# Main stage of the second GNN layer: when the transposed-h operands for the next chunk are mixed, split and rounded on Pool, ScalarE and VectorE

A Trainium2 kernel in raw Bass, reviewed for correctness before it was run.

## The reference

~~~python
import numpy as np
import jax
import jax.numpy as jnp
def _softmax(x, axis=-1):
    return jax.nn.softmax(x, axis=axis)
def _gelu(x):
    return jax.nn.gelu(x, approximate=True)
def _silu(x):
    return jax.nn.silu(x)
def _sigmoid(x):
    return jax.nn.sigmoid(x)
def _layernorm(x, axis=-1, eps=1e-05):
    m = jnp.mean(x, axis=axis, keepdims=True)
    v = jnp.var(x, axis=axis, keepdims=True)
    return (x - m) / jnp.sqrt(v + eps)
def _scatter_add(tgt, idx, src, axis=0):
    return tgt.at[idx].add(src)
def _segment_sum(src, seg, n):
    return jax.ops.segment_sum(src, seg, n)
kernel_name = 'mk_gnn_preln_d2_gnn_r32_520514'
def setup_inputs(seed: int=0):
    np.random.seed(seed)
    _w = jnp.asarray
    def _rec_inputs():
        import jax
        import jax.numpy as jnp
        _gk = jax.random.key(seed)
        x = -0.0003713 + 1 * jax.random.normal(jax.random.fold_in(_gk, 1), (50000, 256), jnp.float32)
        src = jax.random.randint(jax.random.fold_in(_gk, 2), (25000,), 0, 50000, jnp.int32)
        dst = jax.random.randint(jax.random.fold_in(_gk, 3), (25000,), 0, 50000, jnp.int32)
        _o = jnp.argsort(dst, stable=True)
        src = src[_o]
        dst = dst[_o]
        edge_weight = jax.random.uniform(jax.random.fold_in(_gk, 13), (25000,), jnp.float32, 0.0, 0.0312499)
        return (x, src, dst, edge_weight)
    x, src, dst, edge_weight = _rec_inputs()
    def _L0_gnn_setup():
        import jax, jax.numpy as jnp
        import numpy as np
        N = 50000
        E = 50000
        D_IN = 256
        D_OUT = 256
        key = jax.random.key(seed)
        k1, k2, k3, k4, k5 = jax.random.split(key, 5)
        x = jax.random.normal(k1, (N, D_IN), dtype=jnp.float32)
        stdv = 1.0 / np.sqrt(D_IN)
        W = jax.random.normal(k2, (D_OUT, D_IN), dtype=jnp.float32) * stdv
        edge_row = jax.random.randint(k3, (E,), 0, N, dtype=jnp.int32)
        edge_col = jax.random.randint(k4, (E,), 0, N, dtype=jnp.int32)
        edge_val = jax.random.uniform(k5, (E,), dtype=jnp.float32) / 32.0
        return {'x': x, 'W': W, 'edge_row': edge_row, 'edge_col': edge_col, 'edge_val': edge_val}
    _L0_gnn_all = _L0_gnn_setup()
    _L0_gnn_in = {k: v for k, v in _L0_gnn_all.items() if k in ('W',)}
    del _L0_gnn_all
    def _L1_gnn_setup():
        import jax, jax.numpy as jnp
        import numpy as np
        N_NODES = 3125
        N_EDGES = 10000
        D_IN, D_HID, D_OUT = (256, 1024, 256)
        BN_EPS = 1e-05
        key = jax.random.key(seed)
        ks = jax.random.split(key, 6)
        x = jax.random.normal(ks[0], (N_NODES, D_IN), dtype=jnp.float32)
        edge_index = jax.random.randint(ks[1], (2, N_EDGES), 0, N_NODES, dtype=jnp.int64)
        W1 = jax.random.normal(ks[2], (D_IN, D_HID), dtype=jnp.float32) * (1.0 / np.sqrt(D_IN))
        b1 = jnp.zeros((D_HID,), dtype=jnp.float32)
        gamma = jnp.ones((D_HID,), dtype=jnp.float32)
        beta = jnp.zeros((D_HID,), dtype=jnp.float32)
        W2 = jax.random.normal(ks[3], (D_HID, D_OUT), dtype=jnp.float32) * (1.0 / np.sqrt(D_HID))
        b2 = jnp.zeros((D_OUT,), dtype=jnp.float32)
        return {'x': x, 'edge_index': edge_index, 'W1': W1, 'b1': b1, 'gamma': gamma, 'beta': beta, 'W2': W2, 'b2': b2}
    _L1_gnn_all = _L1_gnn_setup()
    _L1_gnn_in = {k: v for k, v in _L1_gnn_all.items() if k in ('W1', 'b1', 'gamma', 'beta', 'W2', 'b2')}
    del _L1_gnn_all
    return {'x': x, 'src': src, 'dst': dst, 'edge_weight': edge_weight, 'L0_gnn_W': _L0_gnn_in['W'], 'L1_gnn_W1': _L1_gnn_in['W1'], 'L1_gnn_b1': _L1_gnn_in['b1'], 'L1_gnn_gamma': _L1_gnn_in['gamma'], 'L1_gnn_beta': _L1_gnn_in['beta'], 'L1_gnn_W2': _L1_gnn_in['W2'], 'L1_gnn_b2': _L1_gnn_in['b2']}
def reference(x, src, dst, edge_weight, L0_gnn_W, L1_gnn_W1, L1_gnn_b1, L1_gnn_gamma, L1_gnn_beta, L1_gnn_W2, L1_gnn_b2):
    import jax
    import jax.numpy as jnp
    def _L0_gnn_ref(x, W, edge_row, edge_col, edge_val):
        import jax, jax.numpy as jnp
        import numpy as np
        N = 50000
        E = 50000
        D_IN = 256
        D_OUT = 256
        support = jnp.einsum('ni,oi->no', x, W)
        msgs = support[edge_col] * edge_val[:, None]
        output = jax.ops.segment_sum(msgs, edge_row, num_segments=N)
        return output
    def _L1_gnn_ref(x, edge_index, W1, b1, gamma, beta, W2, b2):
        import jax, jax.numpy as jnp
        import numpy as np
        N_NODES = 3125
        N_EDGES = 10000
        D_IN, D_HID, D_OUT = (256, 1024, 256)
        BN_EPS = 1e-05
        src, dst = (edge_index[0], edge_index[1])
        agg = jax.ops.segment_sum(x[src], dst, num_segments=x.shape[0])
        h = agg + x
        h1 = h @ W1 + b1
        mean = jnp.mean(h1, axis=0)
        var = jnp.mean(jnp.square(h1 - mean), axis=0)
        h1 = (h1 - mean) * jax.lax.rsqrt(var + BN_EPS) * gamma + beta
        h1 = jax.nn.relu(h1)
        out = jax.nn.relu(h1 @ W2 + b2)
        return out
    edge_index = jnp.stack([src, dst])
    h = jnp.maximum(_layernorm(x, axis=-1), 0.0)
    x = x + _L0_gnn_ref(h, L0_gnn_W, src, dst, edge_weight)
    h = jnp.maximum(_layernorm(x, axis=-1), 0.0)
    x = x + _L1_gnn_ref(h, edge_index, L1_gnn_W1, L1_gnn_b1, L1_gnn_gamma, L1_gnn_beta, L1_gnn_W2, L1_gnn_b2)
    return x
_drawn_inputs = setup_inputs
def setup_inputs(seed=0):
    import zlib
    import numpy as np
    out = dict(_drawn_inputs(seed))
    spreads = {'L1_gnn_b1': (0.0, 0.8),
     'L1_gnn_gamma': (1.0, 0.2),
     'L1_gnn_beta': (0.0, 0.1),
     'L1_gnn_b2': (0.0, 0.1)}
    factors = {'edge_weight': 8.0, 'L0_gnn_W': 5.058}
    for name, (base, spread) in spreads.items():
        noise = np.random.default_rng([zlib.crc32(name.encode()), seed]).standard_normal(out[name].shape)
        drawn = base * np.exp(spread * noise) if base else spread * noise
        out[name] = jnp.asarray(drawn.astype(out[name].dtype))
    for name, factor in factors.items():
        out[name] = (out[name] * factor).astype(out[name].dtype)
    return out
~~~

## The kernel before

This version passed the check below.

Parts that the change does not touch are left out, as marked.

~~~python
def gnn_program(nc, x, src, dst, edge_weight, W, W1, b1, gamma, beta, W2, b2, out):
    from contextlib import ExitStack
    import concourse.bass as bass
    from concourse import mybir
    F32, F32R, I32 = mybir.dt.float32, mybir.dt.float32r, mybir.dt.int32
    ALU = mybir.AluOpType
    ACT = mybir.ActivationFunctionType
    P = 128
    N, D = x.shape
    E = src.shape[0]
    HID = W1.shape[1]
    KB = D // P
    MB = HID // P
    EPS = 1e-5
    QUAD = 4
    COLS = -(-E // (P * QUAD)) * QUAD
    GROUPS = COLS // QUAD
    FULL_EDGE_ROWS = E // COLS
    LAST_EDGES = E - FULL_EDGE_ROWS * COLS
    assert FULL_EDGE_ROWS == P - 1
    EVEN_ROWS = FULL_EDGE_ROWS // 16 * 16
    LOAD_PARTS = 16 * 3
    DUMP_ROWS = P * QUAD
    AHEAD = 4
    RING = (27, 8)
    LEAD = (29, 8)
    SPREAD = GROUPS - 4
    ROWS = 4
    CHUNK = P * ROWS
    FULL_CHUNKS = N // CHUNK
    TAIL_NODES = N - FULL_CHUNKS * CHUNK
    TAIL_ROWS = 3
    TAIL_P = TAIL_NODES // TAIL_ROWS
    assert TAIL_P * TAIL_ROWS == TAIL_NODES and TAIL_P <= P and TAIL_P % 16 == 0
    CHUNKS = FULL_CHUNKS + 1
    assert CHUNKS == 2 * GROUPS
    ZERO_PIECES = 40
    ZERO_LEN = N * D // ZERO_PIECES // P
    assert ZERO_PIECES * P * ZERO_LEN == N * D and ZERO_LEN >= DUMP_ROWS * D // P and ZERO_PIECES + AHEAD + 1 <= GROUPS
    COPY_PIECES = 10
    COPY_PARTS = 2500
    assert N * D % (COPY_PIECES * COPY_PARTS) == 0
    x1_table = nc.dram_tensor("x1_table", (N + DUMP_ROWS, D), F32, kind="Internal").ap()
    agg_table = nc.dram_tensor("agg_table", (N + DUMP_ROWS, D), F32, kind="Internal").ap()
    hT_table = nc.dram_tensor("hT_table", (2, D, CHUNK), F32, kind="Internal").ap()
# ... lines 46 to 49 left out
    with ExitStack() as ctx:
        def sb(name, shape, dt=F32):
            return ctx.enter_context(nc.sbuf_tensor(name, shape, dt))
        def sem(name):
            return ctx.enter_context(nc.semaphore(name))
# ... lines 55 to 95 left out
        SLOT = QUAD * D
        LOADS = 4
        with ExitStack() as edge_stage:
            def edge_sb(name, shape, dt=F32):
                return edge_stage.enter_context(nc.sbuf_tensor(name, shape, dt))
# ... lines 101 to 104 left out
        BOTH_LAYERS = (RING[1] + 5) * SLOT + 2 * QUAD * QUAD * P + 2 * QUAD * P
        ring = [carve(edge_tiles, s * SLOT, QUAD, D)[0] for s in range(RING[1])]
        ring += [carve(edge_ring, s * SLOT, QUAD, D)[0] for s in range(RING[0] - RING[1])]
        EDGE_AT = RING[1] * SLOT
# ... lines 109 to 118 left out
        SQUARE = 32
        BANDS = P // SQUARE
        CB = D // SQUARE
        HALF = CHUNK // 2
        PAIRS = MB // 2
        A11, A12, A22, S1, S2, S3, S4 = range(7)
        B11, B22, B21, T1, T2, T3, T4 = range(7)
        WEIGHT_PARTS, H_PARTS = 7, 7
        HT_SIZE = H_PARTS * HALF
# ... lines 128 to 163 left out
        ps_a = ctx.enter_context(nc.psum_tensor("ps_a", [P, 4, 512], F32))
        ps_b = ctx.enter_context(nc.psum_tensor("ps_b", [P, 4, 512], F32))
# ... lines 166 to 250 left out
        hid_hi_ready = sem("hid_hi_ready")
        hid_lo_ready = sem("hid_lo_ready")
        down_half = sem("down_half")
        down_done = sem("down_done")
        down_read = sem("down_read")
# ... lines 256 to 259 left out
        class Turn:
# ... lines 261 to 274 left out
            def below(self, end):
                return self.per > 0 or 0 <= self.base < end
        def turns(eng, total, head, tail, step, loop=None, per=AHEAD):
            for t in range(head):
                step(Turn(0, 0, t))
# ... lines 280 to 291 left out
        MAIN_PASSES = (CHUNKS - 1 - 3) // LOADS
        def shape_of(n):
            return (TAIL_P, TAIL_ROWS) if isinstance(n, int) and n == CHUNKS - 1 else (P, ROWS)
        def has(n, ahead):
            return not isinstance(n, int) or n + ahead < CHUNKS
        def is_first(n):
            return isinstance(n, int) and n == 0
        def following(n, s, k):
# ... lines 300 to 326 left out
        def halves(j):
            return range(0, 2), range(2, j)
        def main_schedule(eng, step, loop=None):
            step(0, 0, 0)
            def body(i):
# ... lines 332 to 354 left out
        def _(sp):
# ... lines 356 to 427 left out
            def store(n, s, k):
                sp.wait_ge(out_ready, n + 1)
                for rows, parts, bands in band_rows(out, n):
                    sp.dma_start(rows, out_sb[s % 2][parts, bands, :]).then_inc(out_stored[s % 2], 16)
                if has(n, 3):
                    load_hT(n + 3, s + 3)
                if has(n, 2):
                    load_x1_out(n + 2, s)
                if has(n, 6):
                    sp.wait_ge(h_ready, n + 5)
                    load_main(n + 6, s + 6)
                if has(n, 4):
                    store_turned(n + 4, s)
                sp.wait_ge(out_stored[s % 2], 16 * ROWS * turn_of(s, k) + moved_rows(n))
# ... lines 442 to 463 left out
            STORE_PASSES = (CHUNKS - 1 - 6 - 1) // LOADS
# ... lines 465 to 470 left out
        def _(pool):
# ... lines 472 to 478 left out
            pool.memset(zeros[:, :], 0.0).then_inc(consts_ready, 1)
            pool.memset(node_moments[:, :, :, :], 1.0)
            pool.memset(eps_col[:, :], EPS)
            pool.memset(ident[:, :], 0.0)
            pool.memset(ones[:, :], 1.0).then_inc(consts_ready, 1)
            pool.wait_ge(consts_ready, 2)
            pool.affine_select(out=ident[:, :], in_=ident[:, :], compare_op=ALU.not_equal, fill=1.0,
                               base=0, pattern=[[-1, P]], channel_multiplier=1)
            pool.affine_select(out=before[:, :], in_=ones[:, :], compare_op=ALU.is_gt, fill=0.0,
                               base=0, pattern=[[1, P]], channel_multiplier=-1).then_inc(consts_ready, 1)
            for l in layers:
                pool.sem_inc(l.retired, AHEAD)
            def gather(l, op):
                g, a = op // QUAD, op % QUAD
                if a == 0 and g >= l.ring:
                    pool.wait_ge(l.normed_ready, g - l.ring + 1)
                    pool.sem_inc(pool_gate, 1)
                pool.indirect_dma_start(ring[g % l.ring][:, a, :], None, l.gather_from,
                                        bass.IndirectOffsetOnAxis(ap=l.gather_ids[:, op:op + 1], axis=0)
                                        ).then_inc(l.gathered[g % l.ring], 16)
            def wait_message(l, t):
                pool.wait_ge(l.scatter_ready, t + 3)
                pool.wait_ge(l.message_ready, t + 3)
            def scatter(l, t):
                for a in range(QUAD):
                    pool.indirect_dma_start(l.scatter_to,
                                            bass.IndirectOffsetOnAxis(ap=scatter_now[t % AHEAD][:, a:a + 1], axis=0),
                                            message[t % 2][:, a, :], None, compute_op=ALU.add
                                            ).then_inc(l.scattered[t % 2], 16)
            def gathers_before(l, t):
                return QUAD * l.lead + min(t, SPREAD) * QUAD * (GROUPS - l.lead) // SPREAD
            pool.wait_ge(ids_blank, 3)
            pool.wait_ge(dst_loaded, LOAD_PARTS)
            for l in layers:
                if l.n == 1:
                    pool.wait_ge(src_loaded, LOAD_PARTS)
                for op in range(QUAD * l.lead):
                    gather(l, op)
                if l.n == 0:
                    for s in range(2):
                        pool.wait_ge(x1_copied[s], 16 * COPY_PIECES // 2)
                    pool.wait_ge(dump_zeroed, 32)
                else:
                    pool.wait_ge(agg_zeroed, 16 * ZERO_PIECES)
                wait_message(l, 0)
                pool.sem_inc(pool_gate, 1)
                for t in range(GROUPS):
                    scatter(l, t)
                    if t < GROUPS - 1:
                        for op in range(gathers_before(l, t), gathers_before(l, t + 1)):
                            gather(l, op)
                        wait_message(l, t + 1)
                    pool.wait_ge(l.scattered[t % 2], (t // 2 + 1) * (16 * QUAD))
                    pool.sem_inc(l.retired, 1)
            def mix_h(n, after=None):
                half = width(n) // 2
                b12, b11, b22, b21 = (hT_f[:, q * half:(q + 1) * half] for q in range(4))
                t1, t2, t3, t4 = (t_f[:, q * half:(q + 1) * half] for q in range(4))
                pool.wait_ge(hT_loaded, 16 * n + 16)
                if after is not None:
                    pool.wait_ge(hid_lo_ready, MB * after + 2)
                    if not is_first(after):
                        pool.wait_ge(down_half, after)
                if not is_first(n):
                    pool.wait_ge(hT_lo_ready, 2 * n)
                pool.tensor_tensor(t1, b12, b11, ALU.subtract).then_inc(t1_ready, 1)
                pool.tensor_tensor(t3, b22, b12, ALU.subtract)
                pool.wait_ge(t1_ready, n + 1)
                pool.tensor_tensor(t2, b22, t1, ALU.subtract).then_inc(t2_ready, 1)
                pool.wait_ge(t2_ready, n + 1)
                pool.tensor_tensor(t4, b21, t2, ALU.subtract).then_inc(t_ready, 1)
            def main(n, s, k):
                if has(n, 1):
                    mix_h(n + 1, after=n)
                if has(n, 4):
                    pick_norm(n + 4, s % 2)
            def pick_norm(c, s):
                pool.tensor_copy(norm_now[s][:, 0, :], node_rstd[:, bass.ds(c, 1), :].rearrange("p c j -> p (c j)"))
                pool.tensor_copy(norm_now[s][:, 1, :], node_shift[:, bass.ds(c, 1), :].rearrange("p c j -> p (c j)")).then_inc(norm_picked, 1)
            def gram_norm(t):
                s, (p, j) = t.slot(2), shape_of(t.n)
                r = j - 1
                pool.wait_ge(norm_picked, t.n + 1)
                pool.wait_ge(gram_x_loaded[t.slot(LOADS)], t.use(LOADS) * 16 + 16)
                pool.wait_ge(gram_h, t.n + LOADS - 1)
                pool.sem_inc(pool_gate, 1)
                pool.tensor_scalar(relu_ln[s][0:p, r, :], x1_in[t.slot(LOADS)][0:p, r, :], norm_now[s][0:p, 0, r:r + 1],
                                   norm_now[s][0:p, 1, r:r + 1], ALU.mult, ALU.add).then_inc(gram_last_row, 1)
            turns(pool, CHUNKS, 0, 4, gram_norm)
            pool.wait_ge(gram_used, CHUNKS + 2)
            pool.wait_ge(norm_picked, CHUNKS + 2)
            pool.wait_ge(ln_ready, 1)
            pick_norm(2, 0)
            mix_h(0)
            pool.wait_ge(ln_ready, 2)
            pick_norm(3, 1)
            main_schedule(pool, main)
        @block.scalar
        def _(act):
            def load_edges(tile, ids, loaded):
                for p0, p1, cols in ((0, EVEN_ROWS, COLS), (EVEN_ROWS, FULL_EDGE_ROWS, COLS), (FULL_EDGE_ROWS, P, LAST_EDGES)):
                    act.dma_start(tile[p0:p1, 0:cols], ids[p0 * COLS:p0 * COLS + (p1 - p0) * cols].rearrange(
                        "(p c) -> p c", c=cols)).then_inc(loaded, 16)
            act.wait_ge(ids_blank, 1)
            load_edges(gather_ids[1], dst, dst_loaded)
            act.wait_ge(ids_blank, 2)
            load_edges(target_ids[0], src, info_loaded)
            load_edges(weights, edge_weight, info_loaded)
            act.dma_start(w_rows[:, :, :], W.rearrange("(b p) i -> p b i", p=P)).then_inc(w_loaded, 16)
            act.wait_ge(ids_blank, 3)
            load_edges(target_ids[1], dst, info_loaded)
            load_edges(gather_ids[0], src, src_loaded)
            act.wait_ge(wT_done, 1)
            act.activation(wT_hi[:, :, :].rearrange("p k o -> p (k o)"), ps_a[:, 0, 0:KB * D], ACT.Copy).then_inc(wT_ready, 1)
            for l in layers:
                act.sem_inc(l.message_ready, 2)
                act.sem_inc(l.targets_ready, 1)
            act.wait_ge(consts_ready, 2)
            def take_targets(l, t):
                s = t.slot(2)
                act.wait_ge(l.targets_spread, t.n + 1)
                act.wait_ge(l.same_ready, t.n + 1)
                act.activation(targets_sb[s], ps_a[:, 0, :], ACT.Copy).then_inc(l.targets_ready, 1)
            def std(l, t):
                s = t.slot(2)
                act.wait_ge(l.moments_ready, t.n + 1)
                act.activation(row_std[s][:, :], row_moments[s][:, :, 1], ACT.Sqrt, bias=eps_col[:, :]).then_inc(l.std_ready, 1)
            def norm(l, t):
# ... lines 607 to 677 left out
            def prepare(n, s, k, half):
                p, j = shape_of(n)
                if half == 0:
                    act.wait_ge(norm_picked, CHUNKS + n + 1)
                    act.wait_ge(main_loaded[s % 2], 32 * turn_of(s, k) + 32)
                    if not is_first(n):
                        act.wait_ge(h_ready, n)
                for r in halves(j)[half]:
# ... lines 686 to 691 left out
            act.wait_ge(gram_used, CHUNKS + 2)
            act.activation(gram0[:, :], ps_a[:, 0, :], ACT.Copy)
            act.activation(gram1[:, :], ps_a[:, 1, 0:D + P], ACT.Copy).then_inc(bn_act, 1)
            def take_hT(n, s):
                half = width(n) // 2
                act.wait_ge(hT_loaded, 16 * n + 16)
                act.activation(hT_hi[s % 2][:, 0:T1 * half], hT_f[:, half:4 * half], ACT.Copy).then_inc(hT_hi_ready, 1)
            def take_mixed(n, s):
                half = width(n) // 2
                act.wait_ge(t_ready, n + 1)
                act.activation(hT_hi[s % 2][:, T1 * half:H_PARTS * half], t_f[:, 0:4 * half], ACT.Copy).then_inc(hT_hi_ready, 1)
            prepare(1, 1, 0, 0)
            prepare(1, 1, 0, 1)
            take_hT(0, 0)
            take_mixed(0, 0)
            act.wait_ge(bn_pe, 4)
            act.activation(bn_std[:, :], ps_b[:, 1, 0:MB], ACT.Sqrt, bias=eps_col[:, :]).then_inc(bn_act, 1)
            def relu_hidden(n, m):
                w = width(n)
                i, lower = m // 2, m % 2
                act.wait_ge(up_done, MB * n + m + 1)
                if not lower:
                    act.wait_ge(u3_read, PAIRS * n + i + 1)
                if m >= 2 or not is_first(n):
                    act.wait_ge(hid_lo_ready, MB * n + m - 1)
                from_ps = quarters(i)[:, 1:3, 0:w // 2] if lower else quarters(i)[:, 0:4:3, 0:w // 2]
                act.activation(hid[m % 2][:, 0:w].rearrange("p (v x) -> p v x", v=2), from_ps, ACT.Relu,
                               scale=bn_scale[:, m:m + 1], bias=bn_bias[:, m:m + 1]).then_inc(hid_ready, 1)
            def hidden_high(n, m):
                w = width(n)
                if m >= 4 or not is_first(n):
                    act.wait_ge(down_done, MB * n + m - 3)
                act.wait_ge(hid_ready, MB * n + m + 1)
                act.activation(hid_hi[m % 4][:, 0:w], hid[m % 2][:, 0:w], ACT.Copy).then_inc(hid_hi_ready, 1)
            def take_p1_p5(n, i):
                half = width(n) // 2
                act.wait_ge(p1_p5_done, PAIRS * n + i + 1)
                act.activation(quarters(i)[:, 2, 0:half], quarters(i)[:, 0, 0:half], ACT.Copy)
                act.activation(p5_sb[i % 2][:, 0:half], quarters(i)[:, 1, 0:half], ACT.Copy).then_inc(p1_p5_taken, 1)
            def main(n, s, k):
                first = is_first(n)
                if not first:
                    relu_hidden(n - 1, 6)
                take_p1_p5(n, 0)
                if first:
                    prepare(*after_next(n, s, k), 0)
                    prepare(*after_next(n, s, k), 1)
                if not first:
                    hidden_high(n - 1, 6)
                    relu_hidden(n - 1, 7)
                if not first and has(n, 3):
                    prepare(*third_next(n, s, k), 0)
                if not first:
                    hidden_high(n - 1, 7)
                if has(n, 1):
                    take_hT(n + 1, s + 1)
                take_p1_p5(n, 1)
                relu_hidden(n, 0)
                hidden_high(n, 0)
                relu_hidden(n, 1)
                hidden_high(n, 1)
                relu_hidden(n, 2)
                take_p1_p5(n, 2)
                hidden_high(n, 2)
                relu_hidden(n, 3)
                hidden_high(n, 3)
                take_p1_p5(n, 3)
                relu_hidden(n, 4)
                if has(n, 1):
                    take_mixed(n + 1, s + 1)
                if first:
                    prepare(*third_next(n, s, k), 0)
                if has(n, 3):
                    prepare(*third_next(n, s, k), 1)
                hidden_high(n, 4)
                relu_hidden(n, 5)
                hidden_high(n, 5)
            act.wait_ge(bn_ready, 1)
            main_schedule(act, main)
            for m in (6, 7):
                relu_hidden(CHUNKS - 1, m)
                hidden_high(CHUNKS - 1, m)
        @block.vector
        def _(dve):
            class Chain:
                def __init__(self):
                    self.before, self.n = 0, 0
                def then(self, ins):
                    self.n += 1
                    ins.then_inc(dve_step, 1)
                    return self.n
                def wait(self, number=None):
                    dve.wait_ge(dve_step, self.before + (self.n if number is None else number))
            chain = Chain()
            def looped(count, per, body):
                start = chain.before + chain.n
                with dve.Fori(0, count) as i:
                    chain.before, chain.n = i * per + start, 0
                    body(i)
                    assert chain.n == per, chain.n
                chain.before, chain.n = start + count * per, 0
            dve.wait_ge(ids_blank, 3)
            dve.wait_ge(info_loaded, 3 * LOAD_PARTS)
            for n in range(2):
                view = lambda t: t[:, :].rearrange("p (g a) -> p g a", a=QUAD)
                chain.then(dve.tensor_copy(edge_info[n][:, :, 0:QUAD], view(target_ids[n])))
                chain.then(dve.tensor_copy(edge_info[n][:, :, QUAD:2 * QUAD], view(weights)))
                chain.then(dve.tensor_copy(edge_info[n][:, :, 2 * QUAD:3 * QUAD], view(dump_ids)))
                chain.wait()
                dve.tensor_tensor(edge_info[n][:, :, 2 * QUAD:3 * QUAD], edge_info[n][:, :, 2 * QUAD:3 * QUAD],
                                  edge_info[n][:, :, 0:QUAD], ALU.subtract).then_inc(info_built, 1)
            dve.wait_ge(info_built, 2)
            def pick_info(l, t):
                if t.n_above(1):
                    dve.wait_ge(l.scatter_ready, t.n + -1)
                dve.tensor_copy(info_now[t.slot(AHEAD)][:, :],
                                l.info[:, bass.ds(t.n, 1), :].rearrange("p g i -> p (g i)")).then_inc(l.info_ready, 1)
            def row_statistics(l, t):
                dve.wait_ge(l.gathered[t.slot(l.ring)], (t.use(l.ring) + 1) * (16 * QUAD))
                for a in range(QUAD):
# ... lines 812 to 830 left out
            def compare(l, t):
# ... lines 832 to 836 left out
                for a in range(QUAD):
                    ins = dve.tensor_scalar(same[s][:, a, :], targets_sb[s], info[:, a:a + 1], None, ALU.is_equal)
                ins.then_inc(l.same_ready, 1)
            def compare_before(l, t):
# ... lines 841 to 933 left out
            EDGE = 3
            NODE = 4
            for l in layers:
# ... lines 937 to 943 left out
                SPLIT_AT = 8
# ... lines 945 to 1009 left out
            pick_norm(1, 1)
            def hT_low(n, s, mixed):
                half = width(n) // 2
                blocks = slice(T1 * half, H_PARTS * half) if mixed else slice(0, T1 * half)
# ... lines 1014 to 1017 left out
            def add_agg(n, s, k):
                p, j = shape_of(n)
                dve.wait_ge(ln_ready, n + 1)
                dve.wait_ge(main_loaded[s % 2], 32 * turn_of(s, k) + 32)
                if not is_first(n):
                    dve.wait_ge(turned_ready, n)
                by_square = h[0].rearrange("p j d -> p (j d)").rearrange("p (c j e) -> p j c e", c=CB, e=SQUARE)
# ... lines 1025 to 1027 left out
            def turn_squares(n):
                dve.wait_ge(h_ready, n + 1)
                if not is_first(n):
                    dve.wait_ge(hT_stored, 16 * BANDS * n)
                dve.transpose(h_turned, h[0].rearrange("p j d -> p (j d)")).then_inc(turned_ready, 1)
            dve.wait_ge(gram_used, CHUNKS + 2)
            chain.then(dve.tensor_scalar(gram_sum[:, :], ps_a[:, 2, 0:D], 1.0 / N, None, ALU.mult))
            chain.wait()
            dve.scalar_tensor_tensor(mu_row[:, :], ps_a[:, 2, D:2 * D], 1.0 / N, gram_sum[:, :], ALU.mult,
# ... lines 1037 to 1042 left out
            chain.wait()
            dve.tensor_scalar(mu_col[:, :], ps_b[:, 3, 0:KB], 1.0 / P, None, ALU.mult).then_inc(mu_ready, 1)
            chain.then(dve.tensor_tensor(cov[0][:, :], cov[0][:, :], ps_b[:, 0, 0:D], ALU.add))
            chain.then(dve.tensor_tensor(cov[1][:, P:D], cov[1][:, P:D], ps_b[:, 0, D:D + P], ALU.add))
# ... lines 1047 to 1050 left out
            chain.wait()
            dve.tensor_scalar(cov[0][:, P:D], cov[0][:, P:D], 2.0, None, ALU.mult).then_inc(bn_act, 1)
            turn_squares(0)
            for a in range(2):
# ... lines 1055 to 1059 left out
                dve.tensor_tensor(w1_cov[:, 0, half], w1_cov[:, 0, half], w1_cov[:, 1, half], ALU.add).then_inc(bn_act, 1)
            hT_low(0, 0, False)
            hT_low(0, 0, True)
            dve.wait_ge(bn_pe, 4)
            chain.then(dve.tensor_tensor(bn_mean[:, :], ps_b[:, 2, 0:MB], b1_v, ALU.add))
# ... lines 1065 to 1071 left out
            chain.wait()
            chain.then(dve.tensor_tensor(bn_bias[:, :], bn_scale[:, :], bn_mean[:, :], ALU.mult))
            chain.wait()
            dve.tensor_tensor(bn_bias[:, :], bn_bias[:, :], beta_v, ALU.add).then_inc(bn_ready, 1)
            def add_p5_to_u2(n, i):
                half = width(n) // 2
                dve.wait_ge(p1_p5_taken, PAIRS * n + i + 1)
                dve.wait_ge(p6_done, PAIRS * n + i + 1)
                dve.tensor_tensor(quarters(i)[:, 3, 0:half], quarters(i)[:, 2, 0:half], p5_sb[i % 2][:, 0:half], ALU.add).then_inc(u2_read, 1)
            def add_p5_to_u3(n, i):
                half = width(n) // 2
                dve.wait_ge(up_done, MB * n + 2 * i + 1)
                dve.tensor_tensor(quarters(i)[:, 1, 0:half], quarters(i)[:, 2, 0:half], p5_sb[i % 2][:, 0:half], ALU.add).then_inc(u3_read, 1)
            def hidden_low(n, m):
                w = width(n)
                dve.wait_ge(hid_hi_ready, MB * n + m + 1)
                if m >= 4 or not is_first(n):
                    dve.wait_ge(down_done, MB * n + m - 3)
                dve.scalar_tensor_tensor(hid_lo[m % 4][:, 0:w], hid[m % 2][:, 0:w], 1.0, hid_hi[m % 4][:, 0:w].bitcast(F32),
                                         ALU.mult, ALU.subtract).then_inc(hid_lo_ready, 1)
            def read_down(n, s, half):
                p = width(n) // BANDS
                bands = slice(2 * half, 2 * half + 2)
                if half == 0:
                    dve.wait_ge(out_retired, n + 1)
                    dve.wait_ge(down_half, n + 1)
                else:
                    dve.wait_ge(down_done, MB * n + MB)
                chain.then(dve.tensor_tensor(out_sb[s % 2][0:p, bands, :], ps_b[0:p, bands, 0:D],
                                             b2_bc[0:p, :].rearrange("p (a d) -> p a d", a=1).to_broadcast([p, 2, D]), ALU.add))
                chain.wait()
                dve.tensor_tensor(out_sb[s % 2][0:p, bands, :], out_sb[s % 2][0:p, bands, :], ps_b[0:p, bands, D:2 * D],
                                  ALU.add).then_inc(down_read, 1)
            def finish(n, s, k):
                p = width(n) // BANDS
                dve.wait_ge(down_read, 2 * n + 2)
                dve.wait_ge(x1_out_loaded[s % 2], 16 * ROWS * turn_of(s, k) + moved_rows(n))
                dve.scalar_tensor_tensor(out_sb[s % 2][0:p, :, :], out_sb[s % 2][0:p, :, :], 0.0, x1_out[s % 2][0:p, :, :],
                                         ALU.max, ALU.add).then_inc(out_ready, 1)
            def preceding(n, s, k):
                return n - 1, (s - 1) % LOADS, (k if s > 0 else k - 1)
            def main(n, s, k):
                first = is_first(n)
                if not first and has(n, 2):
                    turn_squares(n + 2)
                add_p5_to_u2(n, 0)
                if not first:
                    hidden_low(n - 1, 6)
                add_p5_to_u3(n, 0)
                if not first:
                    hidden_low(n - 1, 7)
                if first:
                    add_agg(*after_next(n, s, k))
                    turn_squares(n + 2)
                if has(n, 1):
                    hT_low(n + 1, s + 1, False)
                add_p5_to_u2(n, 1)
                hidden_low(n, 0)
                add_p5_to_u3(n, 1)
                hidden_low(n, 1)
                if not first:
                    read_down(n - 1, s - 1, 0)
                add_p5_to_u2(n, 2)
                if not first:
                    read_down(n - 1, s - 1, 1)
                add_p5_to_u3(n, 2)
                hidden_low(n, 2)
                hidden_low(n, 3)
                add_p5_to_u2(n, 3)
                if has(n, 1):
                    hT_low(n + 1, s + 1, True)
                if not first:
                    finish(*preceding(n, s, k))
                hidden_low(n, 4)
                add_p5_to_u3(n, 3)
                if has(n, 3):
                    add_agg(*third_next(n, s, k))
                hidden_low(n, 5)
            add_agg(1, 1, 0)
            turn_squares(1)
            main_schedule(dve, main, loop=lambda passes, body: looped(passes, 2 * LOADS, body))
            end = CHUNKS - 1, (CHUNKS - 1) % LOADS, (CHUNKS - 1) // LOADS
            hidden_low(CHUNKS - 1, MB - 2)
            hidden_low(CHUNKS - 1, MB - 1)
            read_down(*end[0:2], 0)
            read_down(*end[0:2], 1)
            finish(*end)
        @block.tensor
        def _(pe):
            for l in layers:
                pe.sem_inc(l.message_done, 2)
                pe.sem_inc(l.counted, 2)
            pe.sem_inc(gram_used, 2)
            pe.wait_ge(consts_ready, 3)
            pe.wait_ge(w_loaded, 16)
            for k in range(KB):
                for o in range(KB):
                    ins = pe.transpose(ps_a[:, 0, k * D + o * P:k * D + (o + 1) * P], w_rows[:, o, k * P:(k + 1) * P], ident[:, :])
            ins.then_inc(wT_done, 1)
            pe.wait_ge(wT_ready, 2)
            def spread(l, t):
                pe.wait_ge(l.info_ready, t.n + 1)
                pe.wait_ge(l.targets_ready, t.n + 1)
                for b in range(QUAD):
                    ins = pe.transpose(ps_a[:, 0, b * P:(b + 1) * P],
                                       info_now[t.slot(AHEAD)][:, b:b + 1].to_broadcast([P, P]), ident[:, :])
                ins.then_inc(l.targets_spread, 1)
            def sum_rows(l, t):
                s = t.slot(2)
                pe.wait_ge(l.same_ready, t.n + 3)
                pe.wait_ge(l.rows_lo_ready, t.n + 1)
                for kb in range(KB):
                    for a in range(QUAD):
                        for part in (rows_hi[s], rows_lo[s]):
                            ins = pe.matmul(ps_a[:, 2 + kb, :], part[:, a, kb * P:(kb + 1) * P], same[s][:, a, :],
                                            start=(a == 0 and part is rows_hi[s]), stop=(a == QUAD - 1 and part is rows_lo[s]))
                    ins.then_inc(l.summed, 1)
            def count(l, t):
                s = t.slot(2)
                pe.wait_ge(l.before_ready, t.n + 1)
                pe.wait_ge(l.scatter_ready, t.n + 2)
                for b in range(QUAD):
                    for a in range(b + 1):
# ... lines 1195 to 1235 left out
            def gram(t):
                s, p, j = t.slot(2), *shape_of(t.n)
                pe.wait_ge(gram_lo, t.n + 3)
                for r in range(j):
                    first = not t.per and t.n == 0 and r == 0
                    last = not t.per and t.n == CHUNKS - 1 and r == j - 1
                    both = gram_in[s][0:p, r, :, :].rearrange("p t d -> p (t d)")
                    pe.matmul(ps_a[:, 0, :], both[:, 0:P], both, start=first, stop=last)
# ... lines 1244 to 1263 left out
            for a in range(2):
                half = slice(a * 512, (a + 1) * 512)
                pe.matmul(ps_a[:, a, :], cov[0][:, 0:P], w1_f[:, 0, half], start=True, stop=True)
                pe.matmul(ps_a[:, 2 + a, :], cov[0][:, P:D], w1_f[:, 0, half], start=True, stop=False)
                pe.matmul(ps_a[:, 2 + a, :], cov[1][:, P:D], w1_f[:, 1, half], start=False, stop=True).then_inc(bn_pe, 1)
            hidden_means(1)
            def product(n, s, i, number):
                weight, part, to, first = {1: (A11, B11, 0, True), 2: (A12, B21, 0, False), 3: (S4, B22, 3, False),
                                           4: (A22, T4, 2, False), 5: (S1, T1, 1, True), 6: (S2, T2, 2, False),
                                           7: (S3, T3, 2, False)}[number]
                half = width(n) // 2
                cols = slice(part * half, (part + 1) * half)
# ... lines 1276 to 1280 left out
            def p5(n, s, i):
                if i == 0:
                    pe.wait_ge(hT_lo_ready, 2 * n + 2)
                if i >= 2 or not is_first(n):
                    pe.wait_ge(hid_ready, MB * n + 2 * i - 2)
                product(n, s, i, 5)
# ... lines 1287 to 1299 left out
            def down(n, m, a):
                p = width(n) // BANDS
                if a == 0:
                    pe.wait_ge(hid_hi_ready, MB * n + m + 1)
                    pe.wait_ge(hid_lo_ready, MB * n + m + 1)
                if m == 0 and a % 2 == 0 and not is_first(n):
                    pe.wait_ge(down_read, 2 * n - 1 + a // 2)
                w2 = w2_hl[:, m, :, :].rearrange("p t d -> p (t d)")
                at = (a if m % 2 else (a + 2) % BANDS) * p
                pe.matmul(ps_b[0:p, a, :], hid_hi[m % 4][:, at:at + p], w2, start=(m == 0), stop=(m == MB - 1), skip_group_check=True)
                ins = pe.matmul(ps_b[0:p, a, 0:D], hid_lo[m % 4][:, at:at + p], w2[:, 0:D], start=False, stop=(m == MB - 1),
                                skip_group_check=True)
                if a == BANDS - 1:
                    ins.then_inc(down_done, 1)
                elif m == MB - 1 and a == 1:
                    ins.then_inc(down_half, 1)
            LAG = 20
            def downs(n):
                for number in range(MB * BANDS - LAG, MB * BANDS):
                    yield None if is_first(n) else (n - 1, number // BANDS, number % BANDS)
                for number in range(MB * BANDS - LAG):
                    yield n, number // BANDS, number % BANDS
# ... lines 1322 to 1332 left out
            ORDER = ("ddd 5 dd 1 d 4 dd 62 dd 73", "5 1 dddd 62 4 d 73", "dd 5 d 1 d 4 d 62 dd 73", "5 1 dddd 62 ddddd 4 73 d")
            def main(n, s, k):
                pieces = downs(n)
                for i in range(PAIRS):
                    for step in ORDER[i].split():
# ... lines 1338 to 1345 left out
                        elif step == "4":
                            if i > 0:
                                p4(n, s, i - 1)
                            elif not is_first(n):
                                p4(n - 1, s - 1, PAIRS - 1)
                        else:
                            for _ in step:
                                piece = next(pieces)
                                if piece:
                                    down(*piece)
                assert next(pieces, None) is None
            main_schedule(pe, main)
            left = [(CHUNKS - 1, number // BANDS, number % BANDS) for number in range(MB * BANDS - LAG, MB * BANDS)]
# ... lines 1359 to 1363 left out
def kernel(x, src, dst, edge_weight, L0_gnn_W, L1_gnn_W1, L1_gnn_b1, L1_gnn_gamma, L1_gnn_beta, L1_gnn_W2, L1_gnn_b2):
# ... lines 1365 to 1367 left out
    from concourse.bass_utils import run_bass_kernel_spmd
    nc = bacc.Bacc("TRN2", target_bir_lowering=False, num_devices=1)
    given = dict(x=x, src=src, dst=dst, edge_weight=edge_weight, W=L0_gnn_W, W1=L1_gnn_W1, b1=L1_gnn_b1,
                 gamma=L1_gnn_gamma, beta=L1_gnn_beta, W2=L1_gnn_W2, b2=L1_gnn_b2)
    arrays = {f"in_{name}": np.ascontiguousarray(a) for name, a in given.items()}
    aps = {name: nc.dram_tensor(f"in_{name}", arrays[f"in_{name}"].shape,
                                mybir.dt.from_np(arrays[f"in_{name}"].dtype), kind="ExternalInput").ap()
           for name in given}
    out = nc.dram_tensor("out", arrays["in_x"].shape, mybir.dt.float32, kind="ExternalOutput").ap()
# ... lines 1377 to 1380 left out
~~~

## The change

The main stage prepares chunk n+1's up-projection operands while chunk n is multiplied. This change lets Pool form the sums t1 to t4 as soon as `hT_f` is loaded and `t_f` is free, without holding them to the progress of chunk n's hidden blocks and chunk n-1's down products. The high and low splits of the loaded blocks, `take_hT` and `hT_low(..., False)`, move later in the ScalarE and VectorE schedules. The early `take_p1_p5`, `relu_hidden` and `hidden_low` steps that feed TensorE then run first.

~~~diff
--- before.py
+++ after.py
@@ -529,17 +529,13 @@
                             gather(l, op)
                         wait_message(l, t + 1)
                     pool.wait_ge(l.scattered[t % 2], (t // 2 + 1) * (16 * QUAD))
                     pool.sem_inc(l.retired, 1)
-            def mix_h(n, after=None):
+            def mix_h(n):
                 half = width(n) // 2
                 b12, b11, b22, b21 = (hT_f[:, q * half:(q + 1) * half] for q in range(4))
                 t1, t2, t3, t4 = (t_f[:, q * half:(q + 1) * half] for q in range(4))
                 pool.wait_ge(hT_loaded, 16 * n + 16)
-                if after is not None:
-                    pool.wait_ge(hid_lo_ready, MB * after + 2)
-                    if not is_first(after):
-                        pool.wait_ge(down_half, after)
                 if not is_first(n):
                     pool.wait_ge(hT_lo_ready, 2 * n)
                 pool.tensor_tensor(t1, b12, b11, ALU.subtract).then_inc(t1_ready, 1)
                 pool.tensor_tensor(t3, b22, b12, ALU.subtract)
@@ -548,9 +544,9 @@
                 pool.wait_ge(t2_ready, n + 1)
                 pool.tensor_tensor(t4, b21, t2, ALU.subtract).then_inc(t_ready, 1)
             def main(n, s, k):
                 if has(n, 1):
-                    mix_h(n + 1, after=n)
+                    mix_h(n + 1)
                 if has(n, 4):
                     pick_norm(n + 4, s % 2)
             def pick_norm(c, s):
                 pool.tensor_copy(norm_now[s][:, 0, :], node_rstd[:, bass.ds(c, 1), :].rearrange("p c j -> p (c j)"))
@@ -742,10 +738,8 @@
                 if not first and has(n, 3):
                     prepare(*third_next(n, s, k), 0)
                 if not first:
                     hidden_high(n - 1, 7)
-                if has(n, 1):
-                    take_hT(n + 1, s + 1)
                 take_p1_p5(n, 1)
                 relu_hidden(n, 0)
                 hidden_high(n, 0)
                 relu_hidden(n, 1)
@@ -753,8 +747,10 @@
                 relu_hidden(n, 2)
                 take_p1_p5(n, 2)
                 hidden_high(n, 2)
                 relu_hidden(n, 3)
+                if has(n, 1):
+                    take_hT(n + 1, s + 1)
                 hidden_high(n, 3)
                 take_p1_p5(n, 3)
                 relu_hidden(n, 4)
                 if has(n, 1):
@@ -1122,10 +1118,8 @@
                     hidden_low(n - 1, 7)
                 if first:
                     add_agg(*after_next(n, s, k))
                     turn_squares(n + 2)
-                if has(n, 1):
-                    hT_low(n + 1, s + 1, False)
                 add_p5_to_u2(n, 1)
                 hidden_low(n, 0)
                 add_p5_to_u3(n, 1)
                 hidden_low(n, 1)
@@ -1136,8 +1130,10 @@
                     read_down(n - 1, s - 1, 1)
                 add_p5_to_u3(n, 2)
                 hidden_low(n, 2)
                 hidden_low(n, 3)
+                if has(n, 1):
+                    hT_low(n + 1, s + 1, False)
                 add_p5_to_u2(n, 3)
                 if has(n, 1):
                     hT_low(n + 1, s + 1, True)
                 if not first:
~~~

## The check

The check is the build for the chip, then a run in the instruction-level simulator with its race detector on. The run must end, and the outputs must be finite and agree with the reference within bounds. The ways it can end:

A. it passes
B. a data race: two accesses to the same memory (SBUF, PSUM or DRAM) that nothing orders, a PSUM bank conflict among them
C. a semaphore race: a wait that different increments can meet, or an increment or clear that is not ordered with a wait and can change what the wait sees
D. deadlock or hang: instructions wait on each other for ever, whether the build finds the cycle, the simulator stops, or the run times out
E. NaN or inf turns up in an output or on the way
F. wrong values: finite, but they differ from the reference by more than the check allows
G. a read of memory that was never written or still holds another tile's data, or an access out of bounds
H. the build refuses the kernel: no space, an operand or instruction that the hardware rules do not allow, or a check of the builder such as low-precision accumulation
I. the chip stops the program with an error

## The review, before the run

**What the change does.** It drops two waits from Pool's `mix_h`: `hid_lo_ready >= MB * after + 2` and `down_half >= after`. It also moves `take_hT(n + 1)` and `hT_low(n + 1, False)` later within the same trip.

**`t_f`.** Pool writes it; `take_mixed` and the mixed `hT_low` read it. `pool.wait_ge(hT_lo_ready, 2 * n)` remains. For chunk n+1 it requires both low splits of chunk n, and the mixed one follows `take_mixed(n)`. Safe.

**`hT_f`.** In steady state the next load is issued from SP's `store`, after `out_ready`. The `finish` behind that `out_ready` still follows the mixed `hT_low` in VectorE order. That split in turn follows `take_hT`, `take_mixed` and the mix. The waits inside `load_hT` are not shown. Likely safe.

**`hT_hi` and `hT_lo`.** The writes only move later, so TensorE's reads of chunk n-1 are at least as finished as before. On each engine the unmixed part still precedes the mixed part, so the counts 2n+1 and 2n+2 keep their meaning.

**Deadlock.** `take_hT(n + 1)` needs `hT_loaded`, which depends on `finish(n - 2)` in VectorE's trip n-1. `hT_low(n + 1, False)` follows `hidden_low(n, 3)`, which needs ScalarE's `hidden_high(n, 3)`, placed after `take_hT`. TensorE needs chunk n+1's operands only in its next trip. No cycle found.

**Numerics, shapes and build.** Operands and arithmetic are unchanged.

**`norm_now`: the place of least trust.** Pool's `main(n)` runs `mix_h(n + 1)` and then `pick_norm(n + 4, s % 2)`. That call overwrites slot n%2, which still holds chunk n+2's scale and shift. ScalarE's `prepare(n + 2, ...)` reads that slot, as its wait on `norm_picked >= CHUNKS + n + 3` indicates.

`pick_norm` contains no wait. The prologue guards the same reuse explicitly, with `pool.wait_ge(ln_ready, 1)` before `pick_norm(2, 0)` and `ln_ready, 2` before `pick_norm(3, 1)`. The main loop has no such line, so its guard had to come from `mix_h`.

Before the change, `hid_lo_ready >= MB * n + 2` needed `hidden_low(n, 1)`, hence `hidden_high(n, 1)` in ScalarE's trip n. ScalarE runs both halves of `prepare(n + 2)` before that point, so the reuse was ordered.

After the change, these orders remain:
- `hT_lo_ready >= 2(n + 1)` reaches back to `take_mixed(n)` in ScalarE's trip n-1. `prepare(*third_next(n, s, k), 1)`, which is chunk n+2's second half in that trip, comes after `take_mixed`. It is not covered.
- `hT_loaded` for n+1 comes from `load_hT` in `store(n - 2)`, after `out_ready >= n - 1`. In VectorE's trip n-1, that `finish` precedes `add_agg(n + 2)`, the step that waits for `ln_ready >= n + 3`.
- SP's own `h_ready >= n + 3` wait comes after that load. The previous store's wait gives only `h_ready >= n + 2`, which is chunk n+1.

Nothing visible therefore orders Pool's write after ScalarE's read. With n = 5, `pick_norm(9, 1)` overwrites slot 1 while `prepare(7, ..., 1)` in ScalarE's trip 4 may still be reading it.

Trip 0 is worse. Both halves of `prepare(2)` come after `take_p1_p5(0, 0)`, while Pool needs only `hT_loaded >= 32` and `hT_lo_ready >= 2` before `pick_norm(4, 0)`.

In time, the hT load and four Pool operations probably put the write after the read, so values may well be right. A detector that follows semaphore order would still report the pair. An unseen wait in `load_hT` that reaches past `prepare(n + 2)` would close the gap.

**Semaphore counts.** `norm_picked`, `t_ready`, `hT_hi_ready` and `hT_lo_ready` have the same increments per trip and the same incrementing engine order. No new ambiguity.

Chances: A 0.13, B 0.78, C 0.02, D 0.03, E 0.005, F 0.02, G 0.005, H 0.005, I 0.005.

Forecast: B

## The result

The version failed with a data race.

~~~text
RaceCondition: Single-core race (core 0)
WRITE(norm_now0) without proper synchronization with prior op READ(norm_now0) which is Activation instruction #1405, but this WRITE is only synchronized with Activation instructions through #1402.
Prior Instruction I-5401 : ACT Activation wait:S[h_ready]>=2 out=[dt.float32@late_set+4096:[[7168, 128], [1, 256]]] in=[dt.float32@x1_rows_set:[[4096, 128], [1, 256]], dt.float32@norm_now0_set+4:[[8, 128], [1, 1]], dt.float32@norm_now0_set:[[8, 128], [1, 1]], 0] func=ActivationFunctionType.Relu 
Current Instruction I-3673 :  PL TensorCopy out=[dt.float32@norm_now0_set:[[8, 128], [1, 4]]] in=[dt.float32@node_rstd_set+16:[[392, 128], [1, 4]]] 
~~~

## The repair

A later version passed the same check. Against the failing version:

~~~diff
--- before.py
+++ after.py
@@ -541,18 +541,19 @@
                 pool.tensor_tensor(t3, b22, b12, ALU.subtract)
                 pool.wait_ge(t1_ready, n + 1)
                 pool.tensor_tensor(t2, b22, t1, ALU.subtract).then_inc(t2_ready, 1)
                 pool.wait_ge(t2_ready, n + 1)
                 pool.tensor_tensor(t4, b21, t2, ALU.subtract).then_inc(t_ready, 1)
             def main(n, s, k):
                 if has(n, 1):
                     mix_h(n + 1)
                 if has(n, 4):
+                    pool.wait_ge(ln_ready, n + 3)
                     pick_norm(n + 4, s % 2)
             def pick_norm(c, s):
                 pool.tensor_copy(norm_now[s][:, 0, :], node_rstd[:, bass.ds(c, 1), :].rearrange("p c j -> p (c j)"))
                 pool.tensor_copy(norm_now[s][:, 1, :], node_shift[:, bass.ds(c, 1), :].rearrange("p c j -> p (c j)")).then_inc(norm_picked, 1)
             def gram_norm(t):
                 s, (p, j) = t.slot(2), shape_of(t.n)
                 r = j - 1
                 pool.wait_ge(norm_picked, t.n + 1)
                 pool.wait_ge(gram_x_loaded[t.slot(LOADS)], t.use(LOADS) * 16 + 16)
~~~

## Why

**The rule the code relies on.** `norm_now` has two slots, and `pick_norm(c, s)` contains no wait of its own. Pool's `main(n)` calls `pick_norm(n + 4, s % 2)`, which overwrites the slot that held chunk n+2's scale and shift. Something earlier in Pool's trip must therefore prove that ScalarE's `prepare` for chunk n+2 has finished reading.

**What proved it before.** `mix_h(n + 1, after=n)` waited for `hid_lo_ready` at `MB * after + 2`. That count needs `hidden_low(n, 1)`, which waits for `hidden_high(n, 1)`. In ScalarE's order, both halves of chunk n+2's `prepare` come before that call. The wait sat among the operand waits of the mix, but it also protected `norm_now`. The change removed it and put nothing in its place.

**Reading the message.** The write's source is `node_rstd_set+16`, four values wide. The rows are 392 long, which is 98 chunks times 4 rows, so the offset counts elements and 16 / 4 is chunk 4. The destination is `norm_now0`. This is `pick_norm(4, 0)` in Pool's trip 0.

The read waits for `h_ready` at 2 and takes element 0 of `norm_now0` and element 4. Those are the scale and shift of row 0, read by a `prepare` with n = 2. It is the first read of `prepare(*after_next(n, s, k), 0)` in ScalarE's trip 0.

**Why nothing orders them.** Before that write, Pool runs `mix_h(1)`. It waits only for `hT_loaded` at 32, for `hT_lo_ready` at 2 and for its own counters. `hT_lo_ready` at 2 reaches back to `take_mixed(0, 0)`, which ScalarE issues before `main_schedule`. `prepare(2, ...)` comes later, after `take_p1_p5(0, 0)`.

The message says the write is ordered only through Activation #1402, against the read at #1405. If the numbers count activations alone, the two copies of `take_p1_p5(0, 0)` are #1403 and #1404, and #1402 is the `bn_std` activation. A path that ends there would be plausible, because `turn_squares(1)` follows `bn_ready` in VectorE order. The lines that would confirm this are left out, so it is not settled.

**The repair.** `pool.wait_ge(ln_ready, n + 3)` before `pick_norm(n + 4, s % 2)` is the only added line. `add_agg(n)` waits for `ln_ready` at n + 1 before it uses chunk n, so n + 3 stands for chunk n+2 finished. In trip 0 the wait is for 3. The prologue applies the same rule: `ln_ready` at 1 before `pick_norm(2, 0)` and at 2 before `pick_norm(3, 1)`.

As these waits and the pass indicate, this is a true ordering between the reader and the writer that reuses its slot, so it cures the fault and does not merely quiet the checker. It closes no cycle: `prepare(n + 2)` needs `norm_picked` at CHUNKS + n + 3, and Pool gives that increment with `pick_norm(n + 2, ...)`, which is issued earlier.

**What is not involved.** The repaired version keeps the later `take_hT` and `hT_low(..., False)` and leaves out both old waits, and it passes. As far as this check shows, moving the splits was therefore harmless, and `mix_h` needs neither wait in the repaired version. Dropping the waits mattered because they also guarded `norm_now`: the `hid_lo_ready` one in each trip, and from trip 1 on the `down_half` one too, since `down(n - 1, 7, 1)` follows `hidden_high(n - 1, 7)`, which ScalarE runs after both halves of `prepare(n + 2)`.

**Left open.** The line that increments `ln_ready` is left out. The tool names one pair only. The code suggests the same gap in later trips, but no run shows it. Whether any value would have come out wrong is not shown either.

## On a chip

The hazard exists on the chip too: the Trainium skill's "Trainium Architecture — The Big Picture" says engines synchronise only through semaphores and that unsynchronised access to the same memory is a real hazard. If Pool's two copies landed first, chunk 2's rows would be normalised with chunk 4's scale and shift, without any error that the code shows. Whether the timing ever lets that happen is not shown, since Pool must first wait for the hT load and run the four subtractions of `mix_h`.

## The review in hindsight

The review was right, and named the buffer, both engines and the missing guard. The deciding step was: "`pick_norm` contains no wait." It then asked what else had ordered the slot's reuse, and found the prologue's explicit `ln_ready` waits beside a main loop that had none.

It traced the removed `hid_lo_ready` wait through `hidden_low` and `hidden_high` to ScalarE's `prepare`. That showed the old wait did a second job for a buffer the change never mentions.

Its remark "Trip 0 is worse" names the very pair the tool reports: `prepare(2)` after `take_p1_p5(0, 0)` against `pick_norm(4, 0)`. It also allowed that the values might come out right while the detector still objects. It does not note that the dropped `down_half` wait ordered the same reuse from trip 1 on, but its forecast does not depend on that.

## What to carry to other kernels

When a change removes a wait, list everything the same engine does after that wait, not only the next instruction, and ask which of those accesses, and which on engines that wait for this one, relied on it; look first for writes that reuse a buffer. A helper that overwrites a rotating slot without a wait of its own depends on whatever its caller happened to wait for. Compare its call sites: if the prologue guards the reuse explicitly and the loop does not, find the loop's guard before touching any wait in front of it. Put a wait for the reader's own completion count directly before the overwrite, as the repair does, and check that the count is raised by the reader's last read.
